# A change to a kernel

A Trainium2 kernel in raw Bass. Each change is traced through the code before it is run; then its result is given, and at the end why.

## The inputs

From the reference program:

~~~python
kernel_name = 'mk_decoder_preln_d1_seqx_r8_06d996'
~~~

The reference program's inputs, by name, type and shape:

~~~text
x: float32 [4, 256, 256]
ctx_1024: float32 [4, 256, 128]
L0_attn_Wq: float32 [256, 256]
L0_attn_Wk: float32 [256, 256]
L0_attn_Wv: float32 [256, 256]
L0_attn_Wo: float32 [256, 256]
L0_xattn_Wq: float32 [128, 128]
L0_xattn_bq: float32 [128]
L0_xattn_Wk: float32 [128, 128]
L0_xattn_bk: float32 [128]
L0_ffn_router_w: float32 [256, 64]
L0_ffn_router_bias: float32 [64]
L0_ffn_wg: float32 [64, 256, 64]
L0_ffn_wu: float32 [64, 256, 64]
L0_ffn_wd: float32 [64, 64, 256]
L0_ffn_swg: float32 [2, 256, 256]
L0_ffn_swu: float32 [2, 256, 256]
L0_ffn_swd: float32 [2, 256, 256]
~~~

## The kernel

This version passes the check below. Parts that the changes do not touch are left out, as marked.

~~~python
from contextlib import ExitStack
import concourse.bass as bass
from concourse import mybir
P = 128
ALU = mybir.AluOpType
ACT = mybir.ActivationFunctionType
F32 = mybir.dt.float32
BF16 = mybir.dt.bfloat16
I32 = mybir.dt.int32
U32 = mybir.dt.uint32
AX = mybir.AxisListType
HEADS = 16
EPS = 1e-5
TOP = 4
MASKED = -1e30
PARTS = 6
MISC_BANKS = 4
GROUP = 8
Y_SLOTS = 4
PT_SLOTS = 8
ROW_SLOTS = TOP
SKIPPED = 8192
def head(k, h):
    stages = [("probs", k, h)]
    if h % 2 == 1:
        stages.append(("causal", k, h // 2))
    if h % 4 == 1 and h > 4:
        stages.append(("pv", k, h // 4 - 1))
    return stages
def stage_order(batches):
    last = batches - 1
    order = [("ln1_stats", 0), ("ln1_apply", 0), ("x_turn", 0), ("qk", 0, 0), ("stack_parts", 0, 0), ("qk", 0, 1), ("stack_parts", 0, 1),
             ("x_weights",)]
    for k in range(batches):
        if k >= 1:
            order.append(("m_turn", k - 1))
        if k >= 2:
            order += [("o_back", k - 2, 0), ("o_back", k - 2, 1)]
        order += [("stack", k, t, x, half) for t in range(2) for x in range(2) for half in range(2)]
        order.append(("v", k))
        project = {0: [("ln1_stats", k + 1)], 2: [("ln1_apply", k + 1)], 4: [("x_turn", k + 1)], 6: [("qk", k + 1, 0)],
                   8: [("stack_parts", k + 1, 0)], 10: [("qk", k + 1, 1)], 12: [("stack_parts", k + 1, 1)]}
        context = {1: [("ctx_turn", k - 1)], 3: [("ctx_qk", k - 1)], 7: [("energy", k - 1)], 9: [("energy_exp", k - 1)],
                   11: [("att_scale", k - 1)], 13: [("att_turn", k - 1)]}
        after = {0: [("o_turn", k - 2)], 2: [("wo", k - 2), ("ln2_stats", k - 2)], 5: [("ln2_apply", k - 2)], 6: [("ln2_turn", k - 2)],
                 8: [("xattn", k - 2), ("ln3_stats", k - 2)], 11: [("ln3_apply", k - 2)], 12: [("ln3_turn", k - 2)],
                 14: [("router", k - 2)], 15: [("router_exp", k - 2)]}
        choice = {0: [("hot", k - 3)], 2: [("choose", k - 3)]}
        for h in range(HEADS):
            order.append(("scores", k, h))
            if k >= 1:
                order += head(k - 1, h)
            for here, stages in ((k >= 3, choice), (k >= 2, after), (k < last, project), (k >= 1, context)):
                order += stages.get(h, []) if here else []
        order.append(("m_parts", k))
        if k >= 1:
            order.append(("pv", k - 1, HEADS // 4 - 1))
    a, b = last - 1, last
    order += [("m_turn", b), ("o_back", a, 0), ("o_back", a, 1), ("ctx_turn", b), ("o_turn", a), ("hot", a - 1), ("ctx_qk", b)]
    after = {0: [("choose", a - 1)], 1: [("wo", a), ("ln2_stats", a)], 3: [("energy", b)], 5: [("energy_exp", b)], 6: [("ln2_apply", a)], 7: [("ln2_turn", a)],
             8: [("att_scale", b)], 10: [("xattn", a), ("ln3_stats", a)], 12: [("att_turn", b)], 15: [("ln3_apply", a)]}
    for h in range(HEADS):
        order += head(b, h) + after.get(h, [])
    order += [("pv", b, HEADS // 4 - 1), ("ln3_turn", a), ("o_back", b, 0), ("o_back", b, 1), ("router", a), ("o_turn", b), ("router_exp", a),
              ("wo", b), ("ln2_stats", b), ("hot", a), ("sh_up", 0), ("sh_mul", 0), ("ln2_apply", b), ("choose", a), ("ln2_turn", b), ("xattn", b),
              ("ln3_stats", b), ("sh_up", 1), ("sh_mul", 1), ("ln3_apply", b), ("ln3_turn", b), ("router", b), ("router_exp", b), ("sh_up", 2), ("hot", b), ("rank",), ("counts",),
              ("choose", b), ("starts",), ("sh_mul", 2)]
    order += [("positions", 0), ("rows", 0), ("positions", 1), ("sh_up", 3), ("sh_mul", 3), ("rows", 1), ("positions", 2), ("positions", 3), ("sh_down", 0),
              ("positions", 4), ("positions", 5), ("sh_down", 1), ("positions", 6), ("positions", 7), ("sh_down", 2), ("sh_down", 3), ("rows", 2),
              ("sh_up", 4), ("sh_mul", 4), ("spans",), ("rows", 3), ("sh_up", 5), ("sh_mul", 5), ("tiles",), ("rows", 4),
              ("sh_up", 6), ("sh_mul", 6), ("rows", 5), ("sh_up", 7), ("sh_mul", 7), ("rows", 6)] + [("sh_down", T) for T in range(4, 8)] + [("rows", 7)]
    return order
IN_MISC = ("x_weights", "x_turn", "qk", "v", "m_turn", "ctx_turn", "ctx_qk", "stack", "energy", "att_turn",
           "o_back", "o_turn", "wo", "ln2_turn", "xattn", "ln3_turn", "router", "pv", "sh_down", "rank", "counts", "spans", "tiles")
def decoder_layer(nc, x, ctx, wq, wk, wv, wo, xwq, xbq, xwk, xbk, rw, rb, wg, wu, wd, swg, swu, swd, out):
    B, S, D = x.shape
    C = ctx.shape[2]
    E, _, F = wg.shape
    SH, _, HS = swg.shape
    DK = D // HEADS
    N = B * S
    NT = N // P
    TB = S // P
    DC = D // P
    HC = SH * HS // P
    PAIRS = N * TOP
    MAX_TILES = -(-(PAIRS // P + E) // GROUP) * GROUP
    MIN_LAST = (PAIRS // P - 1) // GROUP
    MAX_LAST = MAX_TILES // GROUP - 1
    ROW = D + 2
    SCALE = float(DK) ** -0.5
    assert TB == 2 and DC == 2 and C == P and HEADS * DK == D and F * 2 == P and D == 2 * P and HC == 4
    ORDER = stage_order(B)
    NORM = {s[0][:3] + str(s[1]): i for i, s in enumerate([s for s in ORDER if s[0].endswith("_stats")])}
    MISC = {s: i for i, s in enumerate([s for s in ORDER if s[0] in IN_MISC])}
    with ExitStack() as stack:
        def sb(name, shape, dt=F32):
            return stack.enter_context(nc.sbuf_tensor("sb_" + name, shape, dt))
        def sem(name):
            return stack.enter_context(nc.semaphore(name))
        def bank(name):
            return stack.enter_context(nc.psum_tensor("ps_" + name, [P, 512], F32))
# ... lines 103 to 105 left out
        rows_dram = nc.dram_tensor("rows_scratch", (PAIRS + P, ROW), F32, kind="Internal").ap()
        y_dram = nc.dram_tensor("y_scratch", (PAIRS, D), F32, kind="Internal").ap()
        shared_region = sb("attention_or_down", [P, E * D])
        at = [0]
        def part(words):
            at[0] += words
            return shared_region[:, at[0] - words:at[0]]
# ... lines 113 to 140 left out
        ctx_t = early[:, 1280:1536]
        ctx_qk = early[:, 1536:2048].rearrange("p (x t) -> p x t", x=2)
        att = early[:, 2048:2560].rearrange("p (t n) -> p t n", t=TB)
        x_t = early[:, 2560:3072].rearrange("p (c t) -> p c t", c=DC)
# ... lines 145 to 158 left out
        before = sb("before", [E, E])
# ... lines 160 to 236 left out
        def misc_take(eng, s):
            i = MISC[s]
            if i >= MISC_BANKS:
                eng.wait_ge(misc_free[i % MISC_BANKS], i // MISC_BANKS)
            return misc[i % MISC_BANKS]
        def misc_wait(eng, s):
            i = MISC[s]
            eng.wait_ge(misc_full[i % MISC_BANKS], i // MISC_BANKS + 1)
            return misc[i % MISC_BANKS]
        def full(s):
            return misc_full[MISC[s] % MISC_BANKS]
        def free(s):
            return misc_free[MISC[s] % MISC_BANKS]
        def as_bf16(b):
            return b[:, :].bitcast(BF16)
        def key_blocks(blocks, h):
            v = blocks.rearrange("p (a c) -> p a c", a=3)
            return (v[:, 1::-1, :], v[:, 2, :]) if h % 2 == 0 else (v[:, 1:3, :], v[:, 0, :])
        block = stack.enter_context(nc.Block())
        NG = HEADS // 4
        @block.sync
        def _(sp):
# ... lines 259 to 266 left out
            sp.dma_start(x_bias[:, 1:2], xbk.rearrange("(p o) -> p o", o=1)).then_inc(xb_in, 16)
            sp.dma_start(w_o[:, :, :], wo.rearrange("(c p) n -> p c n", p=P)).then_inc(wo_in, 16)
            sp.dma_start(r_w[:, :, :], rw.rearrange("(c p) n -> p c n", p=P)).then_inc(r_in, 16)
            sp.dma_start(r_bias[:, :], rb.rearrange("(o e) -> o e", o=1).broadcast_to([P, E])).then_inc(r_in, 16)
# ... lines 271 to 275 left out
            def load_experts(n):
                nonlocal loads
                for e0, i, w in late[loads:loads + n]:
                    sp.dma_start(gate_up[:, e0:e0 + 8, i, :], w[e0:e0 + 8].rearrange("e (p c) f -> p e (c f)", p=P)).then_inc(gu_in, 16)
                loads += n
# ... lines 281 to 302 left out
            def load_rows(j, i):
                first = nc.sync.value_load(tile_i[0:1, bass.ds(i + MAX_TILES, 1)], min_val=0, max_val=PAIRS)
                if not isinstance(i, int):
                    sp.wait_ge(turned, i - GROUP + 1)
                    sp.wait_ge(pair_here, i - GROUP + 1)
                sp.dma_start(row_in[:, j, :], rows_dram[bass.ds(first, P), :]).then_inc(row_here[j], 16)
# ... lines 309 to 324 left out
        def _(pe):
            def turn(dst, src, idm, s, last):
                ins = pe.transpose(dst, src, idm)
                if last:
                    ins.then_inc(full(s), 1)
            def turn_feat(s, src):
                b = misc_take(pe, s)
                for c in range(DC):
                    for t in range(TB):
                        turn(b[:, (c * TB + t) * P:(c * TB + t + 1) * P], src[:, t, c * P:(c + 1) * P], ident[:, :], s,
                             c == DC - 1 and t == TB - 1)
            pe.wait_ge(ident_ok, 1)
            for s in ORDER:
# ... lines 338 to 373 left out
                elif stage == "scores":
# ... lines 375 to 382 left out
                    R = PARTS * DK
# ... lines 384 to 393 left out
                elif stage == "probs":
# ... lines 395 to 401 left out
                    R = PARTS * DK + 3
# ... lines 403 to 459 left out
                elif stage == "energy":
# ... lines 461 to 463 left out
                    for t in range(TB):
                        ins = pe.matmul(b[:, t * S:(t + 1) * S], ctx_qk[:, 0, t * P:(t + 1) * P], ctx_qk[:, 1, :], start=True, stop=True)
                    ins.then_inc(full(s), 1)
                elif stage == "att_turn":
                    pe.wait_ge(att_ok, a[0] + 1)
                    turn_feat(s, att)
                elif stage == "xattn":
                    k, = a
                    pe.wait_ge(attt_ok, k + 1)
# ... lines 473 to 478 left out
                    ins.then_inc(full(s), 1)
                elif stage == "ln3_turn":
                    pe.wait_ge(ln1_ok, B + a[0] + 1)
                    turn_feat(s, flat[:, a[0] * TB:(a[0] + 1) * TB, :])
                elif stage == "router":
# ... lines 484 to 488 left out
                    for t in range(TB):
                        T = k * TB + t
                        for c in range(DC):
                            ins = pe.matmul(b[:, t * E:(t + 1) * E], flat_t[:, c, T * P:(T + 1) * P], r_w[:, c, :], start=c == 0, stop=c == DC - 1)
                    ins.then_inc(full(s), 1)
                elif stage == "sh_up":
                    i, = a
                    tokens, j = divmod(i, HC)
# ... lines 497 to 510 left out
                elif stage == "sh_down":
                    T, = a
# ... lines 513 to 518 left out
                    ins.then_inc(full(s), 1)
                elif stage == "rank":
                    pe.wait_ge(picked_ok, B)
                    b = misc_take(pe, s)
                    for T in range(NT):
                        pe.matmul(b[:, T * E:(T + 1) * E], before_b[:, :], chose[:, T, :], start=T == 0, stop=False, skip_group_check=True)
                        for T2 in range(T):
                            pe.matmul(b[:, T * E:(T + 1) * E], ones_b[:, :], chose[:, T2, :], start=False, stop=False, skip_group_check=True)
                elif stage == "counts":
                    b = misc_take(pe, s)
                    for T in range(NT):
                        ins = pe.matmul(b[0:E, 0:1], chose[:, T, :], ones_b[:, 0:1], start=T == 0, stop=T == NT - 1)
                    ins.then_inc(full(s), 1)
                elif stage == "starts":
                    pe.wait_ge(span_ok, 1)
                    b = misc[MISC[("rank",)] % MISC_BANKS]
                    pe.matmul(b[:, :], wide[:, 0, :], before[:, :].unsqueeze(1).to_broadcast([E, NT, E]), start=False, stop=True,
                              skip_group_check=True).then_inc(full(("rank",)), 1)
                elif stage == "spans":
                    pe.wait_ge(span_ok, 2)
# ... lines 539 to 541 left out
                elif stage == "tiles":
                    pe.wait_ge(span_ok, 3)
                    b = misc_take(pe, s)
                    M = MAX_TILES
# ... lines 546 to 554 left out
            pe.wait_ge(dw_in, 16 * (E // 16))
            last = nc.tensor.value_load(tile_i[0:1, 2 * MAX_TILES:2 * MAX_TILES + 1], min_val=MIN_LAST, max_val=MAX_LAST)
            groups = last + 1
            xt_b, gu_b, ht_b, y_b = score_banks, prob_banks, misc[0:2], misc[2:4]
            expert = [nc.tensor.alloc_register(f"expert_{j}") for j in range(GROUP)]
            def read_expert(j, i):
                nc.tensor.reg_load(expert[j], tile_i[0:1, bass.ds(i, 1)])
            def expert_of(j):
                return nc.tensor.snap(expert[j], min_val=0, max_val=E - 1)
            def turn_rows(q, j, i):
                pe.wait_ge(row_here[j], q * 16 + 16)
                rows = row_in[:, j, 0:D].rearrange("p (m c) -> p c m", c=DC)
                pe.transpose(xt_b[j % 2][:, 0:P], rows[:, 0, :], ident[:, :])
                pe.transpose(xt_b[j % 2][:, P:2 * P], rows[:, 1, :], ident[:, :]).then_inc(turned, 1)
            def gate_and_up(j, i):
                e = expert_of(j)
                pe.wait_ge(xt_here, i + 1)
                b = gu_b[j % 2]
                for c in range(DC):
                    ins = pe.matmul(b[:, 0:2 * F], xt_in[:, j % 2, c, :], gate_up[:, bass.ds(e, 1), :, c * F:(c + 1) * F],
                                    start=c == 0, stop=c == DC - 1)
                ins.then_inc(gu_done, 1)
            def turn_h(j, i):
                here = i + 1 if isinstance(i, int) else nc.tensor.to_reg(i + 1)
                pe.wait_ge(tiles_ok, 1)
                pe.wait_ge(h_here, here)
                pe.transpose(ht_b[j % 2][0:F, 0:P], h_in[:, j % 2, :], ident[:, :]).then_inc(h_turned, 1)
            def down(j, i):
                e = expert_of(j)
                pe.wait_ge(ht_here, i + 1)
                if not isinstance(i, int) or i >= 2:
                    pe.wait_ge(y_here, i - 1)
                pe.matmul(y_b[j % 2][:, 0:D], ht_in[:, j % 2, :], down_w[:, bass.ds(e, 1), :], start=True, stop=True).then_inc(y_done, 1)
# ... lines 588 to 612 left out
        def _(eng):
            A = nc.scalar
            def load_context(b_):
                eng.dma_start(ctx_sb, ctx[b_].rearrange("(t p) c -> p t c", p=P)).then_inc(ctx_in, 16)
            load_context(0)
            for s in ORDER:
                stage, a = s[0], s[1:]
                if stage in ("ln1_apply", "ln2_apply", "ln3_apply"):
                    k, = a
                    kind = int(stage[2]) - 1
# ... lines 623 to 627 left out
                    ins.then_inc(done, 1)
                if stage == "x_weights":
                    b = misc_wait(eng, s)
                    A.copy(x_wt[:, :, :], b[:, 0:2 * C].rearrange("p (x c) -> p x c", x=2)).then_inc(xwt_ok, 1)
                    eng.wait_ge(xwt_ok, 1)
                    eng.sem_inc(free(s), 1)
                elif stage == "x_turn":
                    k, = a
                    b = misc_wait(eng, s)
                    if k >= 1:
                        misc_wait(eng, ("v", k - 1))
                    A.copy(x_t, b[:, :].rearrange("p (c t) -> p c t", c=DC)).then_inc(xt_ok, 1)
                    eng.wait_ge(xt_ok, k + 1)
                    eng.sem_inc(free(s), 1)
                elif stage == "qk":
                    k, t = a
                    b = misc_wait(eng, s)
                    n = 2 * k + t
                    if n >= 1:
                        eng.wait_ge(stk_ok, n)
                    A.copy(part1, b[:, :]).then_inc(part1_ok, 1)
                elif stage == "v":
                    k, = a
                    b = misc_wait(eng, s)
                    if k >= 2:
                        eng.wait_ge(pv_done, NG * (k - 1))
                    if k == 0:
                        eng.wait_ge(consts, 1)
                    A.copy(v_ones[k % 2][:, :, :, 0:DK], b[:, :].rearrange("p (t h d) -> p t h d", t=TB, h=HEADS)).then_inc(v_ok, 1)
                    eng.wait_ge(v_ok, k + 1)
                    eng.sem_inc(free(s), 1)
                elif stage == "stack":
                    k, t, xx, half = a
                    if half == 1:
                        b = as_bf16(misc_wait(eng, s))
                        if k >= 2:
                            eng.wait_ge(probs_full, HEADS * (k - 1))
                        A.copy(stacks[k % 2][0:PARTS * DK, xx, 8:16, t * P:(t + 1) * P],
                               b[0:PARTS * DK, :].rearrange("p (h t) -> p h t", h=8)).then_inc(stack_ok_a, 1)
                        eng.wait_ge(stack_ok_a, 4 * k + 2 * t + xx + 1)
                        eng.sem_inc(free(s), 1)
                elif stage == "m_turn":
                    k, = a
                    b = as_bf16(misc_wait(eng, s))
                    if k >= 1:
                        eng.wait_ge(m_rows, 16 * k)
                    A.copy(m_t[:, :], b[0:3 * HEADS, 0:S]).then_inc(mt_ok, 1)
                    eng.wait_ge(mt_ok, k + 1)
                    eng.sem_inc(free(s), 1)
                    eng.dma_start(stacks[k % 2][96:99, 0, :, :], m_t[:, :]).then_inc(m_rows, 16)
                elif stage == "probs":
# ... lines 679 to 683 left out
                    A.activation(pt[:, h % PT_SLOTS, :], prob_banks[n % 2][:, 0:3 * P], ACT.Exp, scale=SCALE).then_inc(probs_used, 1)
                elif stage == "pv":
                    k, g = a
                    b = misc_wait(eng, s)
                    eng.sem_inc(pv_done, 1)
                    if g == 0 and k >= 1:
                        misc_wait(eng, ("o_back", k - 1, 1))
                    A.copy(o_t[:, g, :], b[:, 0:S]).then_inc(ot_ok, 1)
                    eng.wait_ge(ot_ok, NG * k + g + 1)
                    eng.sem_inc(free(s), 1)
                elif stage in ("o_turn", "ln2_turn"):
                    k, = a
                    b = misc_wait(eng, s)
                    n = 2 * k + (stage == "ln2_turn") + 1
                    if n >= 2:
                        misc_wait(eng, ("wo", k) if stage == "ln2_turn" else ("xattn", k - 1))
                    A.copy(feat[:, :, :], b[:, :].rearrange("p (c t) -> p c t", c=DC)).then_inc(feat_ok, 1)
                    eng.wait_ge(feat_ok, n)
                    eng.sem_inc(free(s), 1)
                elif stage == "ctx_turn":
                    k, = a
                    b = misc_wait(eng, s)
                    if k >= 1:
                        misc_wait(eng, ("ctx_qk", k - 1))
                    A.copy(ctx_t, b[:, 0:S]).then_inc(ctxt_ok, 1)
                    eng.wait_ge(ctxt_ok, k + 1)
                    eng.sem_inc(free(s), 1)
                    if k + 1 < B:
                        load_context(k + 1)
                elif stage == "ctx_qk":
                    k, = a
                    if k == 0:
                        eng.wait_ge(xb_in, 32)
                    b = misc_wait(eng, s)
                    if k >= 1:
                        misc_wait(eng, ("energy", k - 1))
                    A.activation(ctx_qk[:, 0, :], b[:, 0:S], ACT.Identity, bias=x_bias[:, 0:1])
                    A.activation(ctx_qk[:, 1, :], b[:, S:2 * S], ACT.Identity, bias=x_bias[:, 1:2]).then_inc(ctxqk_ok, 1)
                    eng.wait_ge(ctxqk_ok, k + 1)
                    eng.sem_inc(free(s), 1)
                elif stage == "energy_exp":
                    k, = a
                    eng.wait_ge(emax_ok, k + 1)
                    b = misc_wait(eng, ("energy", k))
                    if k >= 1:
                        misc_wait(eng, ("att_turn", k - 1))
                    for t in range(TB):
                        ins = A.activation(att[:, t, :], b[:, t * S:(t + 1) * S], ACT.Exp, bias=e_max[:, 2 + t:3 + t],
                                           accum_out=e_sum[:, t:t + 1])
                    ins.then_inc(esum_ok, 1)
                    eng.wait_ge(esum_ok, k + 1)
                    eng.sem_inc(free(("energy", k)), 1)
                elif stage == "att_scale":
                    k, = a
                    eng.wait_ge(erec_ok, k + 1)
                    for t in range(TB):
                        ins = A.activation(att[:, t, :], att[:, t, :], ACT.Copy, scale=e_sum[:, 2 + t:3 + t])
                    ins.then_inc(att_ok, 1)
                elif stage == "att_turn":
                    k, = a
                    b = misc_wait(eng, s)
                    if k >= 2:
                        misc_wait(eng, ("xattn", k - 2))
                    A.copy(att_t[:, k % 2, :, :], b[:, :].rearrange("p (c m) -> p c m", c=DC)).then_inc(attt_ok, 1)
                    eng.wait_ge(attt_ok, k + 1)
                    eng.sem_inc(free(s), 1)
                elif stage == "ln3_turn":
                    k, = a
                    b = misc_wait(eng, s)
                    A.copy(flat_t[:, :, k * S:(k + 1) * S], b[:, :].rearrange("p (c t) -> p c t", c=DC)).then_inc(flatt_ok, 1)
                    eng.wait_ge(flatt_ok, k + 1)
                    eng.sem_inc(free(s), 1)
                elif stage == "router_exp":
                    k, = a
                    eng.wait_ge(logits_ok, k + 1)
# ... lines 759 to 762 left out
                    ins.then_inc(expd_ok, 1)
                elif stage == "sh_up":
                    i, = a
                    eng.wait_ge(up_full, i + 1)
# ... lines 767 to 770 left out
                elif stage == "rows":
                    T, = a
                    if T == 0:
                        eng.wait_ge(info_ok, B)
                        misc_wait(eng, ("xattn", B - 1))
                    for slot in range(TOP):
                        if T >= 1:
# ... lines 778 to 780 left out
            eng.wait_ge(tiles_ok, 1)
            last = nc.scalar.value_load(tile_i[0:1, 2 * MAX_TILES:2 * MAX_TILES + 1], min_val=MIN_LAST, max_val=MAX_LAST)
            groups = last + 1
            gu_b, y_b = prob_banks, misc[2:4]
            SENT = 16 * GROUP // Y_SLOTS
            def silu(j, i):
                eng.wait_ge(gu_done, i + 1)
                if not isinstance(i, int) or i >= 2:
                    eng.wait_ge(h_here, i - 1)
                A.activation(sil_in[:, j % 2, :], gu_b[j % 2][:, 0:F], ACT.Silu).then_inc(sil_here, 1)
            def weigh(q, j, i):
                eng.wait_ge(y_done, i + 1)
                if not isinstance(i, int) or i >= Y_SLOTS:
                    eng.wait_ge(y_sent[j % Y_SLOTS], q * SENT + j // Y_SLOTS * 16)
                A.activation(y_out[:, j % Y_SLOTS, :], y_b[j % 2][:, 0:D], ACT.Copy, scale=pair_w[:, j:j + 1]).then_inc(y_here, 1)
# ... lines 796 to 809 left out
            for j in range(GROUP - 3, GROUP):
                weigh(last, j, last * GROUP + j)
        @block.vector
        def _(eng):
            V = nc.vector
            steps = [0]
            def then(ins):
                steps[0] += 1
                ins.then_inc(dve, 1)
                eng.wait_ge(dve, steps[0])
            def stats(kind, k):
                for t in range(TB):
                    ins = V.bn_stats(bn[:, kind, t, :], xres[:, k * TB + t, :])
                then(ins)
                for t in range(TB):
                    ins = V.bn_aggr(mv[:, kind, t, :], bn[:, kind, t, :])
                then(ins)
                V.tensor_scalar(shift[:, kind, :], mv[:, kind, :, 0], -1.0, None, ALU.mult)
                V.tensor_scalar(mv[:, kind, :, 1], mv[:, kind, :, 1], EPS, None, ALU.add).then_inc(var_ok, 1)
            for s in ORDER:
                stage, a = s[0], s[1:]
                if stage in ("ln1_stats", "ln2_stats", "ln3_stats"):
                    k, = a
                    if stage == "ln1_stats":
                        eng.wait_ge(x_in[k], 16)
                    stats(int(stage[2]) - 1, k)
                elif stage == "qk":
                    k, t = a
                    n = 2 * k + t
                    eng.wait_ge(part1_ok, n + 1)
                    b = misc_wait(eng, s)
                    if n >= 1:
                        eng.wait_ge(stk3_ok, n)
                    V.tensor_tensor(rest, b[:, :], part1, ALU.subtract).then_inc(rest_ok, 1)
                    eng.wait_ge(rest_ok, n + 1)
                    eng.sem_inc(free(s), 1)
                    V.tensor_copy(part2, rest).then_inc(part2_ok, 1)
                elif stage == "stack_parts":
                    k, t = a
                    n = 2 * k + t
                    if k >= 1:
                        misc_wait(eng, ("stack", k - 1, t, 1, 1))
                    p1 = part1.rearrange("p (x h d) -> p x h d", x=2, h=HEADS)
                    p2 = part2.rearrange("p (x h d) -> p x h d", x=2, h=HEADS)
                    def three(v):
                        return v.unsqueeze(2).to_broadcast([P, HEADS, 3, DK])
                    def two(v):
                        return v.unsqueeze(2).to_broadcast([P, HEADS, 2, DK])
                    q_, k_ = stk[t][:, 0], stk[t][:, 1]
                    V.tensor_copy(q_[:, :, 0:3, :], three(p1[:, 0]))
                    V.tensor_copy(k_[:, :, 2:5, :], three(p1[:, 1]))
                    eng.wait_ge(part2_ok, n + 1)
                    V.tensor_copy(q_[:, :, 3::2, :], two(p2[:, 0]))
                    ins = V.tensor_copy(k_[:, :, 1::4, :], two(p2[:, 1]))
                    ins.then_inc(stk_ok, 1)
                elif stage == "stack":
                    k, t, xx, half = a
                    if half == 0:
                        b = as_bf16(misc_wait(eng, s))
                        if k >= 2:
# ... lines 870 to 872 left out
                        eng.wait_ge(stack_ok_d, 4 * k + 2 * t + xx + 1)
                        eng.sem_inc(free(s), 1)
                elif stage == "scores":
                    k, h = a
# ... lines 877 to 880 left out
                elif stage == "m_parts":
                    k, = a
                    eng.wait_ge(scores_used, HEADS * (k + 1))
                    if k >= 1:
                        misc_wait(eng, ("m_turn", k - 1))
                    V.tensor_copy(m_max[:, 0, :], m_raw[:, :, 2])
                    then(V.tensor_tensor(m_max[:, 1, :], m_raw[:, :, 0], m_raw[:, :, 1], ALU.max))
                    then(V.tensor_copy(m_part[:, :, 0, :], m_max[:, :, :]))
                    then(V.tensor_tensor(m_rest[:, :, :], m_max[:, :, :], m_part[:, :, 0, :], ALU.subtract))
                    then(V.tensor_copy(m_part[:, :, 1, :], m_rest[:, :, :]))
                    V.tensor_tensor(m_part[:, :, 2, :], m_rest[:, :, :], m_part[:, :, 1, :], ALU.subtract).then_inc(m_part_ok, 1)
                elif stage == "o_back":
                    k, t = a
                    b = misc_wait(eng, s)
                    heads = b[:, :].rearrange("p (h j) -> p h j", j=32)
                    if t == 0 and k >= 1:
                        misc_wait(eng, ("ln2_turn", k - 1))
                    then(V.reciprocal(o_rec[:, :], heads[:, :, DK]))
                    ins = V.tensor_tensor(tok[:, t, :].rearrange("p (h d) -> p h d", h=HEADS), heads[:, :, 0:DK],
                                          o_rec[:, :].unsqueeze(2).to_broadcast([P, HEADS, DK]), ALU.mult)
                    then(ins)
                    eng.sem_inc(free(s), 1)
                    if t == 1:
                        eng.sem_inc(tok_ok, 1)
                elif stage in ("wo", "xattn"):
                    k, = a
                    b = misc_wait(eng, s)
                    xs = xres[:, k * TB:(k + 1) * TB, :]
                    then(V.tensor_tensor(xs, b[:, :].rearrange("p (t n) -> p t n", t=TB), xs, ALU.add))
                    eng.sem_inc(free(s), 1)
                elif stage == "energy":
                    k, = a
                    b = misc_wait(eng, s)
                    then(V.reduce_max(e_max[:, 0:2], b[:, :].rearrange("p (t n) -> p t n", t=TB), AX.X))
                    V.tensor_scalar(e_max[:, 2:4], e_max[:, 0:2], -1.0, None, ALU.mult).then_inc(emax_ok, 1)
                elif stage == "att_scale":
                    k, = a
                    eng.wait_ge(esum_ok, k + 1)
                    V.reciprocal(e_sum[:, 2:4], e_sum[:, 0:2]).then_inc(erec_ok, 1)
                elif stage == "router":
                    k, = a
                    b = misc_wait(eng, s)
                    if k == 0:
                        eng.wait_ge(r_in, 32)
                    then(V.tensor_copy(logits[:, :, :], b[:, 0:TB * E].rearrange("p (t e) -> p t e", t=TB)))
                    eng.sem_inc(free(s), 1)
                    then(V.reduce_max(r_max[:, :], logits[:, :, :], AX.X))
                    V.tensor_scalar(r_max[:, :], r_max[:, :], -1.0, None, ALU.mult).then_inc(logits_ok, 1)
                    then(V.tensor_tensor(biased[:, :, :], logits[:, :, :], r_bias[:, :].unsqueeze(1).to_broadcast([P, TB, E]), ALU.add))
                    for t in range(TB):
                        ins = V.max(top8[:, t, :], biased[:, t, :])
                    then(ins)
                    for t in range(TB):
                        ins = V.max_index(top_i[:, t, :], top8[:, t, :], biased[:, t, :])
                    then(ins)
                    then(V.tensor_copy(top_f[:, :, :], top_i[:, :, :]))
                elif stage == "hot":
                    k, = a
                    T0 = k * TB
                    eng.wait_ge(iota_ok, 1)
                    for t in range(TB):
                        ins = V.tensor_tensor(chosen[:, T0 + t, :, :], iota_e[:, :].unsqueeze(1).to_broadcast([P, TOP, E]),
                                              top_f[:, t, 0:TOP].unsqueeze(2).to_broadcast([P, TOP, E]), ALU.is_equal)
                    then(ins)
# ... lines 945 to 948 left out
                    ins.then_inc(picked_ok, 1)
                elif stage == "choose":
                    k, = a
                    T0 = k * TB
# ... lines 953 to 961 left out
                    eng.sem_inc(info_ok, 1)
                elif stage == "sh_mul":
                    i, = a
                    tokens, j = divmod(i, HC)
                    eng.wait_ge(sil_ok, i + 1)
                    if i == HC:
                        misc_wait(eng, ("sh_down", 3))
                    b = (score_banks, prob_banks)[i % 2][1]
                    V.tensor_tensor(hid[:, j, :], b[:, :], sil[:, i % 2, :], ALU.mult).then_inc(hid_ok, 1)
                elif stage == "sh_down":
                    T, = a
                    b = misc_wait(eng, s)
                    then(V.tensor_tensor(xres[:, T, :], b[:, 0:D], xres[:, T, :], ALU.add))
                    eng.sem_inc(free(s), 1)
                    eng.sem_inc(down_done, 1)
                elif stage == "counts":
                    b = misc_wait(eng, s)
                    then(V.tensor_copy(cnt[:, 0:1], b[0:E, 0:1]))
                    eng.sem_inc(free(s), 1)
                    then(V.tensor_scalar(wide[:, 0, :], ones[0:E, :], cnt[:, 0:1], None, ALU.mult))
                    eng.sem_inc(span_ok, 1)
# ... lines 983 to 986 left out
                elif stage == "spans":
                    b = misc_wait(eng, s)
                    then(V.tensor_copy(cnt[:, 2:4], b[0:E, 0:2]))
                    eng.sem_inc(free(s), 1)
                    then(V.tensor_tensor(cnt[:, 4:5], cnt[:, 2:3], cnt[:, 1:2], ALU.subtract))
                    then(V.tensor_scalar(cnt[:, 5:6], cnt[:, 4:5], float(P), None, ALU.mult))
# ... lines 993 to 1000 left out
                elif stage == "tiles":
                    M = MAX_TILES
# ... lines 1003 to 1006 left out
                    then(V.tensor_scalar(cnt_q[:, :], b[:, 3 * M:3 * M + 1], -1.0, None, ALU.add))
                    eng.sem_inc(free(s), 1)
                    V.tensor_scalar(tile_i[:, 2 * M:2 * M + 1], cnt_q[:, :], GROUP.bit_length() - 1, None, ALU.arith_shift_right)
                    V.tensor_scalar(tile_i[:, M:2 * M], tile_f[:, 0, :], float(PAIRS), None, ALU.min)
                    then(V.tensor_scalar(penalty[:, :], tile_f[:, 1, :], iota_p[:, 0:1], float(SKIPPED), ALU.is_le, ALU.mult))
                    eng.sem_inc(tiles_ok, 1)
                elif stage == "positions":
                    T, = a
                    rank_b = misc_wait(eng, ("rank",))
                    buf = prod[:, T % 2]
                    then(V.tensor_tensor(buf, chosen[:, T, :, :], rank_b[:, T * E:(T + 1) * E].unsqueeze(1).to_broadcast([P, TOP, E]), ALU.mult))
                    if T == NT - 1:
                        eng.sem_inc(free(("rank",)), 1)
                    then(V.reduce_sum(pos_f[:, T * TOP:(T + 1) * TOP], buf, AX.X))
                    V.tensor_copy(pos_i[:, T * TOP:(T + 1) * TOP], pos_f[:, T * TOP:(T + 1) * TOP]).then_inc(pos_ok, 1)
            xt_b, gu_b, ht_b = score_banks, prob_banks, misc[0:2]
            last = nc.vector.value_load(tile_i[0:1, 2 * MAX_TILES:2 * MAX_TILES + 1], min_val=MIN_LAST, max_val=MAX_LAST)
            groups = last + 1
            def take_rows(q, j, i):
                eng.wait_ge(row_here[j], q * 16 + 16)
                if not isinstance(i, int):
                    eng.wait_ge(y_sent[j % Y_SLOTS], q * (16 * GROUP // Y_SLOTS) + 16 * (j // Y_SLOTS - 1))
                V.tensor_copy(pair_w[:, j:j + 1], row_in[:, j, D + 1:D + 2])
                V.tensor_tensor(pair_i[:, j:j + 1], row_in[:, j, D:D + 1], penalty[:, bass.ds(i, 1)], ALU.add).then_inc(pair_here, 1)
            def keep_turned(j, i):
                eng.wait_ge(turned, i + 1)
                V.tensor_copy(xt_in[:, j % 2, :, :], xt_b[j % 2][:, 0:2 * P].rearrange("p (c t) -> p c t", c=DC)).then_inc(xt_here, 1)
            def hidden(j, i):
                eng.wait_ge(sil_here, i + 1)
                V.tensor_tensor(h_in[:, j % 2, :], gu_b[j % 2][:, F:2 * F], sil_in[:, j % 2, :], ALU.mult).then_inc(h_here, 1)
            def keep_h(j, i):
                eng.wait_ge(h_turned, i + 1)
                if not isinstance(i, int) or i >= 2:
                    eng.wait_ge(y_done, i - 1)
                V.tensor_copy(ht_in[:, j % 2, :], ht_b[j % 2][0:F, 0:P]).then_inc(ht_here, 1)
# ... lines 1042 to 1065 left out
        def _(eng):
            G = nc.gpsimd
            steps = [0]
            def then(ins):
                steps[0] += 1
                ins.then_inc(pool, 1)
                eng.wait_ge(pool, steps[0])
# ... lines 1073 to 1077 left out
            def constants():
                G.memset(mask_b[:, :, :], 0.0)
                G.memset(ones[:, :], 1.0)
                G.memset(ones_b[:, :], 1.0)
                then(G.tensor_copy(ident_b[:, :], ident[:, :]))
                for v in v_ones:
                    then(G.memset(v[:, :, :, DK:32], 1.0))
                for st in stacks:
                    then(G.memset(st[96:99, 1, :, :], -1.0))
                then(G.memset(iota_p[:, :], 0.0))
                G.affine_select(out=mask_b[:, :, :], in_=mask_b[:, :, :], pattern=[[0, 2], [-1, P]], compare_op=ALU.is_ge, fill=MASKED, base=0,
                                channel_multiplier=1)
                then(G.affine_select(out=before_b[:, :], in_=ones_b[:, :], pattern=[[1, P]], compare_op=ALU.is_gt, fill=0.0, base=0,
                                     channel_multiplier=-1))
                G.affine_select(out=before[:, :], in_=ones[0:E, 0:E], pattern=[[1, E]], compare_op=ALU.is_gt, fill=0.0, base=0, channel_multiplier=-1)
                then(G.affine_select(out=upto[:, :], in_=ones[0:E, 0:E], pattern=[[1, E]], compare_op=ALU.is_ge, fill=0.0, base=0,
                                     channel_multiplier=-1))
                eng.sem_inc(consts, 1)
            def iotas():
                G.iota(iota_e[:, :], pattern=[[1, E]], base=0, channel_multiplier=0, allow_small_or_imprecise_dtypes=True)
                G.iota(iota_t[:, :], pattern=[[1, MAX_TILES]], base=0, channel_multiplier=0, allow_small_or_imprecise_dtypes=True)
                G.iota(iota_p[:, :], pattern=[[0, 1]], base=0, channel_multiplier=1, allow_small_or_imprecise_dtypes=True)
                then(G.iota(pair_info[:, :, 0].rearrange("p (t k) -> p t k", t=NT), pattern=[[P * TOP, NT], [1, TOP]], base=0,
                            channel_multiplier=TOP, allow_small_or_imprecise_dtypes=True))
                eng.sem_inc(iota_ok, 1)
            norm = 0
            for s in ORDER:
                stage, a = s[0], s[1:]
                if stage in ("ln1_stats", "ln2_stats", "ln3_stats"):
                    norm += 1
                    kind = int(stage[2]) - 1
                    eng.wait_ge(var_ok, norm)
                    then(G.tensor_tensor(rstd[:, kind, :], mv[:, kind, :, 1], neg_half[:, :], ALU.pow))
                    G.tensor_tensor(shift[:, kind, :], shift[:, kind, :], rstd[:, kind, :], ALU.mult).then_inc(rstd_ok, 1)
                    if norm == 1:
                        constants()
                        iotas()
                elif stage == "qk":
                    k, t = a
                    n = 2 * k + t
                    eng.wait_ge(part2_ok, n + 1)
                    if k >= 1:
                        misc_wait(eng, ("stack", k - 1, t, 1, 1))
                    r_ = rest.rearrange("p (x h d) -> p x h d", x=2, h=HEADS)
                    p2 = part2.rearrange("p (x h d) -> p x h d", x=2, h=HEADS)
                    G.tensor_tensor(stk[t][:, 0, :, 4, :], r_[:, 0], p2[:, 0], ALU.subtract)
                    G.tensor_tensor(stk[t][:, 1, :, 0, :], r_[:, 1], p2[:, 1], ALU.subtract).then_inc(stk3_ok, 1)
                elif stage == "hot":
                    k, = a
                    T0 = k * TB
                    if k >= 1:
                        eng.wait_ge(chose_ok, k)
                    misc_wait(eng, ("v", B - 1))
                    eng.wait_ge(expd_ok, k + 1)
                    eng.wait_ge(hot_ok, k + 1)
                    for t in range(TB):
# ... lines 1134 to 1149 left out
            eng.wait_ge(tiles_ok, 1)
            last = nc.gpsimd.value_load(tile_i[0:1, 2 * MAX_TILES:2 * MAX_TILES + 1], min_val=MIN_LAST, max_val=MAX_LAST)
            groups = last + 1
            bound = nc.gpsimd.to_reg(PAIRS - 1)
            def send(j, i):
                here = i + 1 if isinstance(i, int) else nc.gpsimd.to_reg(i + 1)
                eng.wait_ge(pos_ok, 1)
                eng.wait_ge(y_here, here)
                G.indirect_dma_start(y_dram, bass.IndirectOffsetOnAxis(pair_i[:, j:j + 1], 0), y_out[:, j % Y_SLOTS, :], None,
                                     bounds_check=bound, oob_is_err=False).then_inc(y_sent[j % Y_SLOTS], 16)
# ... lines 1160 to 1164 left out
_INS = ['x', 'ctx_1024', 'L0_attn_Wq', 'L0_attn_Wk', 'L0_attn_Wv', 'L0_attn_Wo', 'L0_xattn_Wq', 'L0_xattn_bq', 'L0_xattn_Wk',
        'L0_xattn_bk', 'L0_ffn_router_w', 'L0_ffn_router_bias', 'L0_ffn_wg', 'L0_ffn_wu', 'L0_ffn_wd', 'L0_ffn_swg', 'L0_ffn_swu',
        'L0_ffn_swd']
def kernel(**inputs):
# ... lines 1169 to 1173 left out
    for name in _INS:
        a = np.ascontiguousarray(inputs[name])
        arrays[f"in_{name}"] = a
        args.append(nc.dram_tensor(f"in_{name}", a.shape, mybir.dt.from_np(a.dtype), kind="ExternalInput").ap())
    args.append(nc.dram_tensor("out_0", arrays["in_x"].shape, F32, kind="ExternalOutput").ap())
# ... lines 1179 to 1182 left out
~~~

## The check

Each version is built for the chip and then run in the instruction-level simulator with its race detector on. The run must end, and the outputs must be finite and agree with the reference within bounds. A version can fail by a data race, a semaphore race, a deadlock, NaN or inf, wrong values, a read of memory that it has not written, or a refusal by the build. The simulator fills memory that was never written with NaN and refuses most reads of bytes that still belong to an earlier tile.

## Change 1, to the kernel above

~~~diff
--- before.py
+++ after.py
@@ -24,27 +24,25 @@
     stages = [("probs", k, h)]
     if h % 2 == 1:
         stages.append(("causal", k, h // 2))
-    if h % 4 == 1 and h > 4:
+    if h % 4 == 2 and h > 4:
         stages.append(("pv", k, h // 4 - 1))
     return stages
 def stage_order(batches):
     last = batches - 1
-    order = [("ln1_stats", 0), ("ln1_apply", 0), ("x_turn", 0), ("qk", 0, 0), ("stack_parts", 0, 0), ("qk", 0, 1), ("stack_parts", 0, 1),
-             ("x_weights",)]
+    order = [("ln1_stats", 0), ("ln1_apply", 0), ("x_turn", 0), ("qk", 0, 0), ("split", 0, 0), ("stack_parts", 0, 0), ("qk", 0, 1),
+             ("split", 0, 1), ("v", 0), ("stack_parts", 0, 1), ("x_weights",)]
     for k in range(batches):
-        if k >= 1:
-            order.append(("m_turn", k - 1))
-        if k >= 2:
-            order += [("o_back", k - 2, 0), ("o_back", k - 2, 1)]
-        order += [("stack", k, t, x, half) for t in range(2) for x in range(2) for half in range(2)]
-        order.append(("v", k))
-        project = {0: [("ln1_stats", k + 1)], 2: [("ln1_apply", k + 1)], 4: [("x_turn", k + 1)], 6: [("qk", k + 1, 0)],
-                   8: [("stack_parts", k + 1, 0)], 10: [("qk", k + 1, 1)], 12: [("stack_parts", k + 1, 1)]}
-        context = {1: [("ctx_turn", k - 1)], 3: [("ctx_qk", k - 1)], 7: [("energy", k - 1)], 9: [("energy_exp", k - 1)],
-                   11: [("att_scale", k - 1)], 13: [("att_turn", k - 1)]}
-        after = {0: [("o_turn", k - 2)], 2: [("wo", k - 2), ("ln2_stats", k - 2)], 5: [("ln2_apply", k - 2)], 6: [("ln2_turn", k - 2)],
-                 8: [("xattn", k - 2), ("ln3_stats", k - 2)], 11: [("ln3_apply", k - 2)], 12: [("ln3_turn", k - 2)],
-                 14: [("router", k - 2)], 15: [("router_exp", k - 2)]}
+        for i in range(8):
+            order.append(("stack", k, i // 4, i // 2 % 2, i % 2))
+            if k >= 2 and i in (3, 5):
+                order.append(("o_back", k - 2, i // 4))
+        project = {0: [("ln1_stats", k + 1)], 2: [("ln1_apply", k + 1)], 4: [("x_turn", k + 1)], 6: [("qk", k + 1, 0)], 7: [("split", k + 1, 0)],
+                   8: [("stack_parts", k + 1, 0)], 10: [("qk", k + 1, 1)], 11: [("split", k + 1, 1)], 12: [("stack_parts", k + 1, 1)]}
+        context = {1: [("ctx_turn", k - 1)], 3: [("ctx_qk", k - 1)], 7: [("energy", k - 1)], 8: [("energy_max", k - 1)],
+                   9: [("energy_exp", k - 1)], 11: [("att_scale", k - 1)], 13: [("att_turn", k - 1)]}
+        after = {0: [("o_turn", k - 2)], 2: [("wo", k - 2)], 3: [("wo_add", k - 2), ("ln2_stats", k - 2)], 5: [("ln2_apply", k - 2)],
+                 6: [("ln2_turn", k - 2)], 8: [("xattn", k - 2)], 9: [("xattn_add", k - 2), ("ln3_stats", k - 2)],
+                 11: [("ln3_apply", k - 2)], 12: [("ln3_turn", k - 2)], 14: [("router", k - 2)], 15: [("top", k - 2), ("router_exp", k - 2)]}
         choice = {0: [("hot", k - 3)], 2: [("choose", k - 3)]}
         for h in range(HEADS):
             order.append(("scores", k, h))
@@ -53,19 +51,24 @@
             for here, stages in ((k >= 3, choice), (k >= 2, after), (k < last, project), (k >= 1, context)):
                 order += stages.get(h, []) if here else []
         order.append(("m_parts", k))
+        if k < last:
+            order.append(("v", k + 1))
         if k >= 1:
             order.append(("pv", k - 1, HEADS // 4 - 1))
+        order.append(("m_turn", k))
     a, b = last - 1, last
-    order += [("m_turn", b), ("o_back", a, 0), ("o_back", a, 1), ("ctx_turn", b), ("o_turn", a), ("hot", a - 1), ("ctx_qk", b)]
-    after = {0: [("choose", a - 1)], 1: [("wo", a), ("ln2_stats", a)], 3: [("energy", b)], 5: [("energy_exp", b)], 6: [("ln2_apply", a)], 7: [("ln2_turn", a)],
-             8: [("att_scale", b)], 10: [("xattn", a), ("ln3_stats", a)], 12: [("att_turn", b)], 15: [("ln3_apply", a)]}
+    order += [("ctx_turn", b), ("o_back", a, 0), ("o_back", a, 1), ("o_turn", a), ("hot", a - 1), ("ctx_qk", b)]
+    after = {0: [("choose", a - 1)], 1: [("wo", a)], 2: [("wo_add", a), ("ln2_stats", a)], 3: [("energy", b)], 4: [("energy_max", b)],
+             5: [("energy_exp", b)], 6: [("ln2_apply", a)], 7: [("ln2_turn", a)], 8: [("att_scale", b)], 10: [("xattn", a)],
+             11: [("xattn_add", a), ("ln3_stats", a)], 12: [("att_turn", b)], 14: [("ln3_apply", a)]}
     for h in range(HEADS):
         order += head(b, h) + after.get(h, [])
-    order += [("pv", b, HEADS // 4 - 1), ("ln3_turn", a), ("o_back", b, 0), ("o_back", b, 1), ("router", a), ("o_turn", b), ("router_exp", a),
-              ("wo", b), ("ln2_stats", b), ("hot", a), ("sh_up", 0), ("sh_mul", 0), ("ln2_apply", b), ("choose", a), ("ln2_turn", b), ("xattn", b),
-              ("ln3_stats", b), ("sh_up", 1), ("sh_mul", 1), ("ln3_apply", b), ("ln3_turn", b), ("router", b), ("router_exp", b), ("sh_up", 2), ("hot", b), ("rank",), ("counts",),
-              ("choose", b), ("starts",), ("sh_mul", 2)]
-    order += [("positions", 0), ("rows", 0), ("positions", 1), ("sh_up", 3), ("sh_mul", 3), ("rows", 1), ("positions", 2), ("positions", 3), ("sh_down", 0),
+    order += [("ln3_turn", a), ("pv", b, HEADS // 4 - 1), ("router", a), ("o_back", b, 0), ("o_back", b, 1), ("top", a), ("router_exp", a), ("o_turn", b),
+              ("sh_up", 0), ("wo", b), ("wo_add", b), ("ln2_stats", b), ("hot", a), ("sh_mul", 0), ("sh_up", 1), ("ln2_apply", b),
+              ("choose", a), ("sh_mul", 1), ("ln2_turn", b), ("xattn", b), ("xattn_add", b), ("ln3_stats", b), ("sh_up", 2), ("ln3_apply", b),
+              ("sh_mul", 2), ("ln3_turn", b), ("router", b), ("sh_up", 3), ("top", b), ("router_exp", b), ("hot", b), ("rank",), ("counts",),
+              ("choose", b), ("starts",), ("sh_mul", 3)]
+    order += [("positions", 0), ("rows", 0), ("positions", 1), ("rows", 1), ("positions", 2), ("positions", 3), ("sh_down", 0),
               ("positions", 4), ("positions", 5), ("sh_down", 1), ("positions", 6), ("positions", 7), ("sh_down", 2), ("sh_down", 3), ("rows", 2),
               ("sh_up", 4), ("sh_mul", 4), ("spans",), ("rows", 3), ("sh_up", 5), ("sh_mul", 5), ("tiles",), ("rows", 4),
               ("sh_up", 6), ("sh_mul", 6), ("rows", 5), ("sh_up", 7), ("sh_mul", 7), ("rows", 6)] + [("sh_down", T) for T in range(4, 8)] + [("rows", 7)]
@@ -833,16 +836,16 @@
                     if stage == "ln1_stats":
                         eng.wait_ge(x_in[k], 16)
                     stats(int(stage[2]) - 1, k)
-                elif stage == "qk":
+                elif stage == "split":
                     k, t = a
                     n = 2 * k + t
                     eng.wait_ge(part1_ok, n + 1)
-                    b = misc_wait(eng, s)
+                    b = misc_wait(eng, ("qk", k, t))
                     if n >= 1:
                         eng.wait_ge(stk3_ok, n)
                     V.tensor_tensor(rest, b[:, :], part1, ALU.subtract).then_inc(rest_ok, 1)
                     eng.wait_ge(rest_ok, n + 1)
-                    eng.sem_inc(free(s), 1)
+                    eng.sem_inc(free(("qk", k, t)), 1)
                     V.tensor_copy(part2, rest).then_inc(part2_ok, 1)
                 elif stage == "stack_parts":
                     k, t = a
@@ -902,28 +905,29 @@
                     eng.sem_inc(free(s), 1)
                     if t == 1:
                         eng.sem_inc(tok_ok, 1)
-                elif stage in ("wo", "xattn"):
-                    k, = a
-                    b = misc_wait(eng, s)
+                elif stage in ("wo_add", "xattn_add"):
+                    k, = a
+                    product = (stage[:-4], k)
+                    b = misc_wait(eng, product)
                     xs = xres[:, k * TB:(k + 1) * TB, :]
                     then(V.tensor_tensor(xs, b[:, :].rearrange("p (t n) -> p t n", t=TB), xs, ALU.add))
-                    eng.sem_inc(free(s), 1)
-                elif stage == "energy":
-                    k, = a
-                    b = misc_wait(eng, s)
+                    eng.sem_inc(free(product), 1)
+                elif stage == "energy_max":
+                    k, = a
+                    b = misc_wait(eng, ("energy", k))
                     then(V.reduce_max(e_max[:, 0:2], b[:, :].rearrange("p (t n) -> p t n", t=TB), AX.X))
                     V.tensor_scalar(e_max[:, 2:4], e_max[:, 0:2], -1.0, None, ALU.mult).then_inc(emax_ok, 1)
                 elif stage == "att_scale":
                     k, = a
                     eng.wait_ge(esum_ok, k + 1)
                     V.reciprocal(e_sum[:, 2:4], e_sum[:, 0:2]).then_inc(erec_ok, 1)
-                elif stage == "router":
-                    k, = a
-                    b = misc_wait(eng, s)
+                elif stage == "top":
+                    k, = a
+                    b = misc_wait(eng, ("router", k))
                     if k == 0:
                         eng.wait_ge(r_in, 32)
                     then(V.tensor_copy(logits[:, :, :], b[:, 0:TB * E].rearrange("p (t e) -> p t e", t=TB)))
-                    eng.sem_inc(free(s), 1)
+                    eng.sem_inc(free(("router", k)), 1)
                     then(V.reduce_max(r_max[:, :], logits[:, :, :], AX.X))
                     V.tensor_scalar(r_max[:, :], r_max[:, :], -1.0, None, ALU.mult).then_inc(logits_ok, 1)
                     then(V.tensor_tensor(biased[:, :, :], logits[:, :, :], r_bias[:, :].unsqueeze(1).to_broadcast([P, TB, E]), ALU.add))
@@ -1112,7 +1116,7 @@
                     if norm == 1:
                         constants()
                         iotas()
-                elif stage == "qk":
+                elif stage == "split":
                     k, t = a
                     n = 2 * k + t
                     eng.wait_ge(part2_ok, n + 1)
~~~

### Trace

1. The diff, in its order.
 - `head`: `pv` moves from h = 5, 9, 13 to h = 6, 10, 14 (misc banks, `pt` slots, `pv_done`).
 - Opening list: `split` entries are added, and `("v", 0)` now comes before `x_weights`.
 - Batch loop: `m_turn`, `o_back` and `v` are moved; `split`, `energy_max`, `wo_add`, `xattn_add` and `top` are added. This touches the misc bank numbering, `v_ones[k % 2]` and `m_rows`.
 - End of batch: `("v", k + 1)`, then `("pv", k - 1, 3)`, then `("m_turn", k)`.
 - Tail: reordered, with `sh_up`/`sh_mul` 0 to 3 pulled earlier.
 - Vector and Pool branches are renamed to the new stages, with bank names taken from the producing stage. No buffer, shape or instruction is new.

2. Sizes. The order names `positions` 0 to 7 and `rows` 0 to 7, and the asserts fix TB = 2, so NT = 8, B = 4 and last = 3. HEADS = 16 gives NG = 4.

3. Renamed stages: does any bank lookup miss? `IN_MISC` holds `qk`, `wo`, `xattn`, `energy` and `router`, and holds none of the new names. The new branches call `misc_wait(eng, ("qk", k, t))`, `free(("qk", k, t))`, `product = (stage[:-4], k)` (which gives `("wo", k)` and `("xattn", k)`), `("energy", k)` and `("router", k)`. All are keys of `MISC`. ACT still waits under the old names. `NORM` counts `_stats` stages and every one of them survives. This closes.

4. Late releases: can the tensor engine need a bank whose release stands later in the order? A bank is reused four misc stages on.
 - `qk` at h = 6 is freed at `split` in h = 7, where the project list runs before the context list, so `energy` comes after `split`.
 - `qk` at h = 10 is freed at h = 11; only the next head's `probs` and `causal` lie between.
 - `wo` at h = 2 is freed at `wo_add` in h = 3, before `ctx_qk`.
 - `xattn` at h = 8 is freed at h = 9.
 - `router` at h = 14 is freed at `top` in h = 15.
 - `energy` at h = 7 is freed by `energy_exp` at h = 9, with only `xattn` between.
 - In the tail, `router` for a has two `o_back` stages before `top`.
 No gap reaches four misc stages, so these waits close.

5. Opening list. Misc numbers are `x_turn` 0, `qk` 1, `qk` 2, `v` 3, `x_weights` 4. `x_weights` reuses bank 0, freed by ACT in `x_turn`, which is earlier. ACT in `("v", 0)` waits `eng.wait_ge(consts, 1)`. Pool runs `constants()` inside its first stats stage, before any `split`, and that depends on `var_ok` only. This closes for k = 0.

6. Split order. In Vector, `split` n = 1 waits `stk3_ok` 1, which Pool raises in its own `split` n = 0 after `part2_ok` 1. ACT in `qk` n = 1 waits `stk_ok` 1, raised in `stack_parts` 0, which precedes `("qk", 0, 1)`. This closes.

7. Moved `pv` inside a batch. At h = 6 the group is 6 // 4 - 1 = 0, at h = 10 it is 1, at h = 14 it is 2; group 3 follows the batch. Eight `pt` slots mean head 8 reuses head 0's slot, and group 0 at h = 6 comes before `probs` 8. Head 12 comes after group 1 at h = 10. The waits in `probs` are left out, but the order itself has no inversion here.

8. Moved `v`: does its reuse wait still precede nothing it depends on? ACT in `v` has `if k >= 2:` then `eng.wait_ge(pv_done, NG * (k - 1))`. ACT in `pv` has `eng.sem_inc(pv_done, 1)`. So ACT itself raises the count this wait reads, one per `pv` stage, and ACT walks ORDER in sequence.
 - Before the change, `("v", k)` stood in iteration k, after `("pv", k - 2, 3)` at the end of iteration k - 1. The count was then exactly 4 × (k - 1), so the wait matched with nothing to spare.
 - After the change, iteration k appends `("v", k + 1)` and only then `("pv", k - 1, NG - 1)`.

9. The count by hand.
 - Iteration 0: `("v", 1)` is appended. Its index is 1, so the `pv_done` wait is skipped. No `pv` exists yet. It passes.
 - Iteration 1: heads run `head(0, h)`, giving `("pv", 0, 0)` at h = 6, `("pv", 0, 1)` at h = 10 and `("pv", 0, 2)` at h = 14. `pv_done` reaches 3. Then `m_parts`, then `("v", 2)`: 1 < 3, so it is appended. ACT's index is 2, and it waits `pv_done >= 4 * (2 - 1) = 4`.
 - The fourth increment belongs to `("pv", 0, 3)`, the very next entry of ORDER, which ACT reaches only after leaving `("v", 2)`.
 - Iteration 2 would show the same: `("v", 3)` asks for 8 with 7 counted.

10. Could another increment supply the fourth? The tensor engine's `pv` branch is left out. However, the passing order needs exactly one increment per `pv` for the bound NG × (k - 1) to mean that the batch two back is finished, and the printed ACT line gives exactly that one. The wait also guards something real: `v_ones[k % 2]` for batch 2 is the buffer of batch 0, which `("pv", 0, 3)` still reads. Nothing printed supplies another count.

11. Does the stuck point spread? ACT stands at `("v", 2)` for ever. The later `o_back`, `probs` and `tiles` work needs ACT's copies, for instance `o_t` and the `pt` tiles, so the tensor engine runs out of free banks and Vector waits behind it. The Trainium skill's page on debugging hangs lists an unsatisfiable set of semaphore waits as a usual cause of a kernel hang. This is one, on a single in-order engine.

12. Remaining places, briefly. `m_turn` at the end of batch k follows `m_parts` of k, and its `m_rows` wait of 16 × k counts DMAs issued in earlier `m_turn` stages. `x_turn` k + 1 at h = 4 waits on `("v", k)`, now one iteration earlier. `o_back` inside the `stack` run needs `pv` of batch k - 2 group 3, appended in iteration k - 1. In the tail, `sh_up` and `sh_mul` alternate so that parity i % 2 is consumed before reuse: `sh_mul` 0 precedes `sh_up` 2 and `sh_mul` 1 precedes `sh_up` 3. None of these is met before iteration 1 ends with a surer fault.

13. Weighing. The wait in `("v", 2)` on ACT for `pv_done` 4 can be met only by ACT's own later stage, whatever the timing of the other engines. It is certain on every schedule and comes early, at the end of the second batch. The forecast is that the run hangs there.

Verdict before the run: it deadlocks (chance of passing: 3 in 100).

### Result

The version deadlocked.

~~~text
DeadlockException: Deadlock detected!
simulate(): machine quiescent with 30 timeline(s) still parked — deadlock:
  core 0 I-2785: parked on SemWait { wait: SyncWait { sync_type: semaphore, id: 151, ant_name: Some("pv_done"), wait_mode: sem_ge_imm, wait_value: Some(4), wait_reg: None }, receive_overhead_ns: 8 }
  core 0 I-3758: parked on SemWait { wait: SyncWait { sync_type: semaphore, id: 116, ant_name: Some("misc_full1"), wait_mode: sem_ge_imm, wait_value: Some(11), wait_reg: None }, receive_overhead_ns: 11 }
  core 0 I-4785: parked on SemWait { wait: SyncWait { sync_type: semaphore, id: 125, ant_name: Some("var_ok"), wait_mode: sem_ge_imm, wait_value: Some(4), wait_reg: None }, receive_overhead_ns: 35 }
[cut]
~~~

## Trying a fix

Steps 8 and 9 found this fault: the parked wait on `pv_done` for 4 is ACT's in `("v", 2)`, one entry ahead of `("pv", 0, 3)`. Appending that `pv` first cures `("v", 3)` too and leaves the guard whole; the other printed parks follow, and the message is cut.

~~~diff
--- before.py
+++ after.py
@@ -52,8 +52,8 @@
                 order += stages.get(h, []) if here else []
         order.append(("m_parts", k))
+        if k >= 1:
+            order.append(("pv", k - 1, HEADS // 4 - 1))
         if k < last:
             order.append(("v", k + 1))
-        if k >= 1:
-            order.append(("pv", k - 1, HEADS // 4 - 1))
         order.append(("m_turn", k))
     a, b = last - 1, last
~~~

ACT now counts 4 before `("v", 2)` and 8 before `("v", 3)`, exactly what `NG * (k - 1)` asks. Swapping two neighbouring misc stages renumbers their banks consistently; `pv` of batch k - 1 needs only the older `v`. A second fault, hidden so far, may lie in the reordered tail, where `sh_up` 0 to 3 come earlier and the tensor engine's waits are left out. Passing is likely. Chance of passing: 84 in 100.

The patched version passed the check.

The run confirms that the reorder lets the check finish; the patched version was not run on a chip. It cures the fault: ACT's guard stays whole. Given up is starting `("v", k + 1)` ahead of the last `pv`; placing it after `m_turn` would meet the count too. "needs only the older `v`" holds among `v` stages alone: `pv` also needs its `pt` tiles. No second fault showed in the tail.

## Why change 1 failed

The rule follows from the code: a wait cannot be met by an increment behind it in the same engine's program order. Before the change, `("v", k)` stood behind the `stack` stages of its own iteration, so the preceding iteration had already appended the `pv` it counts. A chip would hang too (not run): the Trainium skill's hang page lists unsatisfiable semaphore waits as a cause.

The trace in hindsight. Step 9 decided it, and the message prints that very wait.

Step 1 is loose about the tail: `sh_mul` 0 is not pulled earlier, since it still stands between `("hot", a)` and `("ln2_apply", b)`. The verdict did not rest on that.

Step 4 has one slip: "only the next head's `probs` and `causal` lie between". `("scores", k, 11)` also lies between `qk` at h = 10 and `split` at h = 11, as does `ln3_apply` when k ≥ 2. None of these is a misc stage, so its conclusion stands.

Step 10 rested partly on the left-out tensor `pv` branch; the failing run settles that no other increment supplied the fourth. Step 7 left the `probs` waits open; the patched version passed with those `pv` places unchanged. Step 11 fits the three parked waits that are printed; the rest of the 30 are cut. Step 12 ends with a false sentence, "None of these is met before iteration 1 ends": `("m_turn", 0)` closes iteration 0, and `x_turn` 1 and 2 stand at h = 4 of iterations 0 and 1, all ahead of `("v", 2)`; the verdict did not rest on it.

To carry over. When a stage is moved earlier in an order that every engine walks, recount each semaphore wait in it without the increments that the same engine issues after that place, since those can never meet it. The other increments, from any engine or DMA, must reach the count without themselves needing that wait to pass.
